# A change to a kernel

A Trainium2 kernel in raw Bass. Each change is traced through the code before it is run; then its result is given, and at the end why.

## The inputs

From the reference program:

~~~python
kernel_name = 'mk_decoder_postln_d2_seqx_r4_f53d2a'
~~~

The reference program's inputs, by name, type and shape:

~~~text
x: float32 [16, 128, 512]
ctx_2048: float32 [16, 128, 512]
pos_BxS2: int32 [16, 128]
itok_BxS_4096_4607: int32 [16, 128]
mask_BxS2_bk0: bool [16, 128]
L0_attn_A_log: float32 [512, 16]
L0_attn_x_proj_w: float32 [32, 512]
L0_attn_x_proj_b: float32 [32]
L0_attn_dt_proj_w: float32 [512, 512]
L0_attn_dt_proj_b: float32 [512]
L0_attn_out_proj_w: float32 [512, 512]
L0_attn_out_proj_b: float32 [512]
L0_xattn_Wq: float32 [2048, 512]
L0_xattn_Wk: float32 [512, 512]
L0_xattn_Wv: float32 [512, 512]
L0_xattn_Wo: float32 [512, 2048]
L0_xattn_q_norm_w: float32 [128]
L0_xattn_k_norm_w: float32 [128]
L0_ffn_W_g: float32 [2048, 512]
L0_ffn_W_u: float32 [2048, 512]
L0_ffn_W_d: float32 [512, 2048]
L1_attn_Wq: float32 [512, 512]
L1_attn_Wk: float32 [128, 512]
L1_attn_Wv: float32 [128, 512]
L1_attn_Wo: float32 [512, 512]
L1_xattn_norm_w: float32 [512]
L1_xattn_wq: float32 [512, 512]
L1_xattn_wk: float32 [512, 512]
L1_xattn_wv: float32 [512, 512]
L1_xattn_wo: float32 [512, 512]
L1_xattn_wg: float32 [512, 512]
L1_ffn_gate_w: float32 [64, 512]
L1_ffn_mask_up_w: float32 [8, 512, 8]
L1_ffn_gate_proj_w: float32 [8, 352, 512]
L1_ffn_up_proj_w: float32 [8, 352, 512]
L1_ffn_down_proj_w: float32 [8, 512, 352]
L1_ffn_inv_map: int32 [8, 8]
~~~

## The kernel

This version passes the check below. Parts that the changes do not touch are left out, as marked.

~~~python
import concourse.bass as bass
from concourse import mybir
from contextlib import ExitStack
F32 = mybir.dt.float32
BF16 = mybir.dt.bfloat16
I32 = mybir.dt.int32
U8 = mybir.dt.uint8
ALU = mybir.AluOpType
ACT = mybir.ActivationFunctionType
AX = mybir.AxisListType
P = 128
SEQS = 16
D = 512
KB = D // P
ROUND = 12582912.0
class Frame:
    def __init__(self, nc, stack):
        self.nc, self.stack = nc, stack
        free = sorted(nc.free_semaphores)
        lasting, even = 4, 54
# ... lines 21 to 27 stand in the diff
        self.identb = self.sb("identb", [P, P], BF16)
        self.neghalf = self.sb("neghalf", [P, 32], F32)
    def sb(self, name, shape, dt, stack=None):
        return (stack or self.stack).enter_context(self.nc.sbuf_tensor(name, shape, dt))
    def ps(self, name, shape, dt, stack):
        return stack.enter_context(self.nc.psum_tensor(name, shape, dt))
    def sem(self, name):
        return self.sem_stack.enter_context(self.nc.semaphore(name, next(self.numbers)))
    def clear_bank(self, b):
        self.sem_stack.close()
        self.numbers = iter(self.banks[b])
        with self.nc.Block() as block:
            @block.gpsimd
            def _(pool):
                pool.sem_clear(range(self.banks[b][0], self.banks[b][-1] + 1))
class Count:
    def __init__(self, frame, name, per=1):
        self.sem, self.per = frame.sem(name), per
    def at(self, s, n=None):
        return s * self.per + (self.per if n is None else n)
class WeightLoader:
    def __init__(self, fr, st, tag, width=2048, buffers=2, stage=None):
        self.fr = fr
        self.WIDTH, self.N = width, buffers
        self.stage = stage or [fr.sb(f"{tag}_wstage{j}", [P, self.WIDTH], F32, st)[:, :] for j in range(buffers)]
        self.loaded = [fr.sem(f"{tag}_wloaded{j}") for j in range(buffers)]
        self.high_done = fr.sem(f"{tag}_whigh")
        self.chunks = []
    def add(self, dram, high, low, func=ACT.Copy):
# ... lines 57 to 60 left out
    def sync(self, sp, low_done, first=0, last=None):
        for c, (src, _, low, _) in list(enumerate(self.chunks))[first:last]:
            if c >= self.N:
                sp.wait_ge(self.high_done, c - self.N + 1)
                sp.wait_ge(low_done, c - self.N + 1)
            sp.dma_start(self.stage[c % self.N][:, 0:src.shape[1]], src).then_inc(self.loaded[c % self.N], 16)
    def scalar(self, act, first=0, last=None):
        for c, (src, high, _, func) in list(enumerate(self.chunks))[first:last]:
# ... lines 69 to 73 left out
        for c, (src, high, low, _) in list(enumerate(self.chunks))[first:last]:
# ... lines 75 to 80 left out
def setup(fr, c_ident):
    nc = fr.nc
    loaded, made = fr.sem("setup_loaded"), fr.sem("setup_made")
    with nc.Block() as block:
        @block.sync
        def _(sp):
# ... lines 87 to 89 left out
        def _(dve):
# ... lines 91 to 93 left out
class LayerNorm:
    STEPS = 5
    def __init__(self, fr, st, tag, eps=1e-5, r=None):
        self.fr, self.eps = fr, eps
        self.r = fr.sb(f"{tag}_ln_r", [P, D], F32, st) if r is None else r
        self.stats = fr.sb(f"{tag}_ln_stats", [P, 6], F32, st)
        self.mv = fr.sb(f"{tag}_ln_mv", [P, 2], F32, st)
        self.ve = fr.sb(f"{tag}_ln_ve", [P, 1], F32, st)
        self.rstd = fr.sb(f"{tag}_ln_rstd", [P, 1], F32, st)
        self.steps = Count(fr, f"{tag}_ln_steps", self.STEPS)
        self.power = Count(fr, f"{tag}_ln_power")
        self.passed = fr.sem(f"{tag}_ln_passed")
    def vector(self, dve, s, branch, branch_free, factor=None):
        X, c = self.fr.X[:, s, :], self.steps
# ... lines 108 to 132 left out
class QuarterNorm:
    QS = SEQS // 4
    def __init__(self, fr, st, tag, eps=1e-5):
        self.fr, self.eps = fr, eps
        self.stats = fr.sb(f"{tag}_qn_stats", [P, self.QS, 6], F32, st)
        self.mv = fr.sb(f"{tag}_qn_mv", [P, self.QS, 2], F32, st)
        self.ve = fr.sb(f"{tag}_qn_ve", [P, self.QS], F32, st)
        self.rstd = fr.sb(f"{tag}_qn_rstd", [P, self.QS], F32, st)
        self.stat = Count(fr, f"{tag}_qn_stat", self.QS)
        self.aggr = Count(fr, f"{tag}_qn_aggr", 2)
        self.power = Count(fr, f"{tag}_qn_power")
        self.normed = Count(fr, f"{tag}_qn_normed", self.QS)
        self.passed = fr.sem(f"{tag}_qn_passed")
# ... lines 146 to 167 left out
class Quantizer:
    def __init__(self, fr, st, tag, least=None):
        self.fr, self.least = fr, least
        self.amax = fr.sb(f"{tag}_q_amax", [P, 1], F32, st)
        self.s = fr.sb(f"{tag}_q_s", [P, 1], F32, st)
        self.r = fr.sb(f"{tag}_q_r", [P, 1], F32, st)
        self.t = fr.sb(f"{tag}_q_t", [P, D], F32, st)
        self.q = fr.sb(f"{tag}_q_int", [P, D], BF16, st)
        self.steps = Count(fr, f"{tag}_q_steps", 6)
    def vector(self, dve, s, y, inverse):
# ... lines 178 to 187 left out
        dve.tensor_scalar(self.t[:, :], self.t[:, :], -128.0, ROUND, ALU.max, ALU.add).then_inc(c.sem, 1)
    def scalar(self, act, s):
        act.wait_ge(self.steps.sem, self.steps.at(s, 5))
        act.activation(self.q[:, :], self.t[:, :], ACT.Copy, bias=-ROUND).then_inc(self.steps.sem, 1)
def stage_ffn(fr, w_g, w_u, w_d, *next_weights):
# ... lines 193 to 196 left out
    TW = QS * P
    CW, BUFS = 1024, 5
    with ExitStack() as st:
# ... lines 200 to 211 left out
        invw = [fr.sb(f"f_invw{j}", [P, P], F32, st) for j in range(2)]
        invb = [fr.sb(f"f_invb{j}", [P, TW], F32, st) for j in range(2)]
# ... lines 214 to 219 left out
        ps_g = [fr.ps(f"f_psg{j}", [P, TW], F32, st) for j in range(2)]
# ... lines 221 to 227 stand in the diff
        power = Count(fr, "f_pow")
        y_ready = Count(fr, "f_y")
        inv_wide = Count(fr, "f_invwide")
        inv_turned = Count(fr, "f_invturned")
        inv_ready = Count(fr, "f_invready")
# ... lines 233 to 239 left out
        high = Count(fr, "f_high", HB)
# ... lines 241 to 246 stand in the diff
                chunks.append((src[:, a:a + CW], dst[:, :, :, :].rearrange("p b k n -> p (b k n)")[:, a:a + CW]))
# ... lines 248 to 250 left out
        def ahead(q, b, at):
# ... lines 252 to 257 left out
        def _(sp):
            for c, (src, _) in enumerate(chunks):
                if c >= BUFS:
                    sp.wait_ge(signed, c - BUFS + 1)
                sp.dma_start(wstage[c % BUFS], src).then_inc(w_loaded[c % BUFS], 16)
            sp.wait_ge(signed, len(chunks))
            at = 0
            for src in next_weights:
                sp.dma_start(fr.ahead[:, at:at + src.shape[1]], src).then_inc(fr.ahead_loaded, 16)
                at += src.shape[1]
        @block.gpsimd
        def _(pool):
# ... lines 270 to 292 left out
        def _(dve):
# ... lines 294 to 312 left out
            def widen(s):
                j = s % 2
                dve.wait_ge(qz[j].steps.sem, qz[j].steps.at(s // 2, 3))
                if s >= 2:
                    dve.wait_ge(inv_turned.sem, inv_turned.at(s - 2))
                dve.tensor_copy(invw[j][:, :], inv[:, s:s + 1].broadcast_to([P, P])).then_inc(inv_wide.sem, 1)
            def gate_scale(q, b):
                dve.wait_ge(g_done.sem, g_done.at(q, b + 1))
                if b == 0:
                    dve.wait_ge(inv_ready.sem, inv_ready.at(QS * q + QS - 1))
# ... lines 323 to 325 left out
                dve.tensor_tensor(gs[b % 2][:, :], ps_g[b % 2][:, :], invb[q % 2][:, :], ALU.mult).then_inc(scaled.sem, 1)
# ... lines 327 to 332 left out
                dve.tensor_tensor(prod[b % 2][:, :], ps_u[b % 2][:, :], silu[b % 2][:, :], ALU.mult).then_inc(prod_done.sem, 1)
# ... lines 334 to 339 stand in the diff
                normal(s)
# ... lines 341 to 344 left out
            for q in range(TQ):
                for b in range(HB):
# ... lines 347 to 351 left out
                    for at, step in ((-1, statistics), (0, normal), (1, quantize), (1, widen)):
                        s = ahead(q, b, at)
# ... lines 354 to 359 left out
                    if q and b in (4, 8, 12):
# ... lines 361 to 366 stand in the diff
                ln.vector_end(dve, s)
        @block.scalar
        def _(act):
# ... lines 370 to 382 left out
            def copy_inverse(s):
                act.wait_ge(inv_turned.sem, inv_turned.at(s))
# ... lines 385 to 391 stand in the diff
                if n >= 2:
                    act.wait_ge(prod_done.sem, n - 1)
                act.activation(silu[b % 2][:, :], gs[b % 2][:, :], ACT.Silu).then_inc(silu_done.sem, 1)
            def high_part(q, b):
                act.wait_ge(prod_done.sem, prod_done.at(q, b + 1))
# ... lines 397 to 402 stand in the diff
                copy_inverse(s)
                for c in ((0, 1), (2,), (3, 4), (5, 6))[s]:
                    sign(c)
            for q in range(TQ):
                for b in range(HB):
# ... lines 408 to 415 left out
                    for at, step in ((2, integers), (5, copy_q), (5, copy_inverse)):
# ... lines 417 to 422 stand in the diff
            def turn_q(s):
# ... lines 424 to 429 left out
                mm.then_inc(q_turned.sem, 1)
# ... lines 431 to 437 stand in the diff
# ... lines 438 to 463 left out
            def up_rows(b, s):
# ... lines 465 to 467 left out
                for w, out in ((sg, ps_g), (su, ps_u)):
                    for k in range(KB):
# ... lines 470 to 475 stand in the diff
                for b in range(2):
                    up_rows(b, s)
            for q in range(TQ):
                for b in range(HB):
# ... lines 480 to 483 left out
# ... lines 484 to 489 stand in the diff
def stage_moe(fr, w_router, w_sections, inv_map, expert_id, part_mask, out, scale_dram):
    nc = fr.nc
    G, E = 8, 64
    GE = E // G
    IB = 3
    I = IB * P
    R = 2 * 4 * GE
    M = 2 * R
    S = len(SECTIONS)
# ... lines 499 to 501 left out
    TW = T // TQ
# ... lines 503 to 505 left out
    RING = 4
    with ExitStack() as st:
# ... lines 508 to 526 left out
        top = fr.sb("m_top", [P, SEQS, 8], F32, st)
# ... lines 528 to 530 left out
        scale = [fr.sb(f"m_scale{j}", [P, TW], F32, st) for j in range(RING)]
# ... lines 532 to 540 left out
        bank = [fr.ps(f"m_bank{j}", [P, 512], F32, st) for j in range(8)]
# ... lines 542 to 621 left out
        def _(sp):
# ... lines 623 to 626 left out
            def next_weights(c):
# ... lines 628 to 1092 left out
def stage_xattn(fr, positions, freqs, norms, ctxT, wq, wk, wv, wo):
    nc = fr.nc
    HD, KV, GH = 128, 4, 4
# ... lines 1096 to 1139 left out
        top = fr.sb("a_top", [P, GH], F32, st)
        shift = fr.sb("a_shift", [P, GH], F32, st)
# ... lines 1142 to 1147 left out
        ps_t = [fr.ps(f"a_pst{j}", [P, 512], F32, st) for j in range(2)]
        ps_v = fr.ps("a_psv", [P, 512], F32, st)
        ps_o = fr.ps("a_pso", [P, 512], F32, st)
        wl = WeightLoader(fr, st, "a", 1024, 3, wstage)
        wlow = fr.sem("a_wlow")
        for src, h, l in ((wk, wkh[:, :, :].rearrange("p k n -> p (k n)"), wkl[:, :, :].rearrange("p k n -> p (k n)")),
                          (wq, wqh[:, :, :, :].rearrange("p g k n -> p (g k n)"), wql[:, :, :, :].rearrange("p g k n -> p (g k n)")),
                          (wv, wvh[:, :, :].rearrange("p k n -> p (k n)"), wvl[:, :, :].rearrange("p k n -> p (k n)"))):
# ... lines 1156 to 1186 left out
        topped = Count(fr, "a_topped", 4)
        shifted = Count(fr, "a_shifted", 4)
# ... lines 1189 to 1200 left out
        def turns(turn, eng):
            turn(0, 0, start=0)
            turn(1, 1, start=1)
            with eng.Fori(1, SEQS // 2 - 1) as i:
                turn(2 * i, 0)
                turn(2 * i + 1, 1)
            turn(SEQS - 2, 0, last_x=True)
            turn(SEQS - 1, 1, last=True, last_x=True)
# ... lines 1209 to 1227 left out
            def turn(s, p, start=None, last=False, last_x=False):
                for g in range(4):
                    if g == 0 and not last_x:
                        context(s + 2)
                    if start == 0 and g:
                        wl.sync(sp, wlow, first_wo + 2 * g + 1, min(first_wo + 2 * g + 3, nchunks))
                    if g and not last:
                        turn_chunk(s + 1, 2 * g - 2, 1 - p)
                        turn_chunk(s + 1, 2 * g - 1, 1 - p)
# ... lines 1237 to 1319 left out
            def turn(s, p, start=None, last=False, last_x=False):
                for g in range(4):
                    if g and not last:
                        turned_low(s + 1, 2 * g - 2)
                    if not last_x:
                        if g == 0:
                            x_copy(s + 2)
                            angles(s + 2)
                        if g == 2:
                            c_low_part(s + 2, p)
                        if g == 3:
                            tables(s + 2, p)
                    if g == 0 and start is None:
                        ln.gpsimd(pool, s - 2)
                    if g and not last:
                        turned_low(s + 1, 2 * g - 1)
                    if not last:
                        front(s + 1, g, 1 - p)
                    if start == 0:
                        wl.vector(pool, wlow, *wo_part(g))
# ... lines 1340 to 1517 left out
            def turn(s, p, start=None, last=False, last_x=False):
                for g in range(4):
                    maxima(s, g, p)
                    if g:
                        prob_low(s, g - 1)
                    elif start != 0:
                        prob_low(s - 1, 3)
                    if g == 0 and start is None:
                        end(s - 2)
                    normalize(s, g)
                    if g == 0 and not last_x:
                        x_low_part(s + 2, p)
                    if not last:
                        chunk(s + 1, 2 * g, 1 - p)
                    if g:
                        attn_low(s, g - 1)
                    elif start != 0:
                        attn_low(s - 1, 3)
                    if g == 2 and not last_x:
                        bound(s + 2)
                    if not last:
                        chunk(s + 1, 2 * g + 1, 1 - p)
                    if g == 1 and start is None:
                        ln.vector_end(dve, s - 2)
# ... lines 1542 to 1634 left out
            def turn(s, p, start=None, last=False, last_x=False):
                for g in range(4):
                    scores(s, g, p)
                    if g:
                        turn_probs(s, g - 1)
                    elif start != 0:
                        turn_probs(s - 1, 3)
                    if not last:
                        chunk(s + 1, 2 * g, 1 - p)
                    if g:
                        values(s, g - 1, p)
                    elif start != 0:
                        values(s - 1, 3, 1 - p)
                    if g == 0 and not last_x:
                        turn_x(s + 2, p)
                    if not last:
                        chunk(s + 1, 2 * g + 1, 1 - p)
                    if start == 1 and g == 0:
                        pe.wait_ge(wlow, nchunks)
                    if start != 0:
                        if g == 0 and last_x:
                            pe.wait_ge(out_read.sem, out_read.at(s - 2))
                        project(s - 1, g)
# ... lines 1658 to 1668 left out
def late(s, k):
    return not isinstance(s, int) or s >= k
# ... lines 1671 to 1677 left out
    turn(0, 0, first=True)
# ... lines 1679 to 1684 left out
def stage_ssm(fr, x_in, xT, w_dt, b_dt, w_x, b_x, w_out, b_out, a_log, bc_dram):
# ... lines 1686 to 1688 left out
    TW = QS * P
    UNITS = N * QS
    RING, LAG = 8, 5
    with ExitStack() as st:
        wl = WeightLoader(fr, st, "s", 1024, 3)
        wlow = fr.sem("s_wlow")
# ... lines 1695 to 1697 left out
        for src, (h, l) in ((w_dt, wdt), (w_x, wx), (w_out, wout)):
# ... lines 1699 to 1778 left out
        def bank(kind, q, i=0):
# ... lines 1780 to 2073 left out
        def _(pe):
# ... lines 2075 to 2188 left out
class SplitNorm:
    QS = SEQS // 4
    def __init__(self, fr, st, tag, eps=1e-5):
        self.fr, self.eps = fr, eps
        self.stats = fr.sb(f"{tag}_qn_stats", [P, self.QS, 6], F32, st)
        self.mv = fr.sb(f"{tag}_qn_mv", [P, self.QS, 2], F32, st)
        self.ve = fr.sb(f"{tag}_qn_ve", [P, self.QS], F32, st)
        self.rstd = fr.sb(f"{tag}_qn_rstd", [P, self.QS], F32, st)
        self.stat = Count(fr, f"{tag}_qn_stat", self.QS)
        self.aggr = Count(fr, f"{tag}_qn_aggr")
        self.power = Count(fr, f"{tag}_qn_power", 2)
        self.normed = Count(fr, f"{tag}_qn_normed", self.QS)
# ... lines 2201 to 2220 left out
        X = self.fr.X[:, self.QS * q + s, :]
# ... lines 2222 to 2231 left out
def groups_before(s, g):
    if isinstance(s, int):
        return 0 if s < 0 else 4 * SEQS if s >= SEQS else 4 * s + g
# ... lines 2235 to 2243 stand in the diff
        self.kd = [sb(f"{tag}_kd{j}", [P, 2, 4, key_groups, P], BF16, st) for j in range(2)]
        self.v = [sb(f"{tag}_v{j}", [P, key_groups * P], F32, st) for j in range(2)]
# ... lines 2246 to 2252 stand in the diff
        self.pT = sb(f"{tag}_pT", [P, 4 * P], F32, st)
# ... lines 2254 to 2256 left out
        self.ps_s = ps(f"{tag}_pss", [P, 512], F32, st)
        self.ps_v = ps(f"{tag}_psv", [P, 512], F32, st)
        self.diag = Count(fr, f"{tag}_diag")
        self.q_ready = Count(fr, f"{tag}_qready")
# ... lines 2261 to 2267 stand in the diff
        self.high = Count(fr, f"{tag}_high", 4)
# ... lines 2269 to 2272 left out
    def clear(self, pool, j, g):
        b = self.kd[j][:, :, :, :, :].rearrange("p x h c t -> p (x h c t)")
        n = b.shape[1] // 4
        pool.memset(b[:, g * n:(g + 1) * n], 0.0).then_inc(self.diag.sem, 1)
    def scores(self, pe, s, g, p, bias):
# ... lines 2278 to 2289 left out
        else:
            pe.wait_ge(self.other.exps.sem, self.other.exps.at(len(self.other.single) - 1))
# ... lines 2292 to 2294 left out
        mm = three(pe, out[:, :].rearrange("p (h t) -> p h t", h=4), (self.qTh[p][:, g, :], self.qTl[p][:, g, :]),
                   (self.kd[p][:, 0, :, k, :], self.kd[p][:, 1, :, k, :]), False, True)
        mm.then_inc(self.scored.sem, 1)
    def alone(self, s):
        return isinstance(s, int) and s in self.single
    def prob_of(self, s, g):
        return self.second if self.alone(s) and g % 2 else self.prob
    def scores_of(self, s, g):
        return self.other.ps_s if self.alone(s) and g % 2 else self.ps_s
# ... lines 2304 to 2327 left out
    def exponentials(self, act, s, g, p):
        act.wait_ge(self.shifted.sem, self.shifted.at(s, g + 1))
# ... lines 2330 to 2336 left out
        if g == 0 and late(s, 2):
# ... lines 2338 to 2344 stand in the diff
        act.wait_ge(self.turned.sem, self.turned.at(s, g + 1))
        if g or late(s, 1):
            act.wait_ge(self.pv.sem, self.pv.at(s, g) if g else self.pv.at(s - 1))
        if self.alone(s):
            act.activation(self.pT[:, :], self.ps_t[:, :], ACT.Copy).then_inc(self.low.sem, 1)
            act.sem_inc(self.high.sem, 1)
        else:
# ... lines 2352 to 2365 stand in the diff
        dve.wait_ge(self.high.sem, self.high.at(s, g + 1))
        dve.tensor_tensor(self.pTl.rearrange("p h t -> p (h t)"), self.ps_t[:, :],
                          self.pTh.rearrange("p h t -> p (h t)"), ALU.subtract).then_inc(self.low.sem, 1)
    def divide(self, dve, s, p):
# ... lines 2370 to 2372 left out
        dve.reciprocal(self.rtotal[:, :], self.total[p][:, :]).then_inc(self.recip.sem, 1)
        dve.wait_ge(self.recip.sem, self.recip.at(s))
        dve.tensor_tensor(self.o[:, :].rearrange("p (h d) -> p h d", h=16),
                          self.ps_v[:, :].rearrange("p (h d) -> p h d", h=16),
                          self.rtotal[:, :].unsqueeze(2).broadcast_to([P, 16, self.HW]), ALU.mult).then_inc(self.o_ready.sem, 1)
def stage_pair(fr, rope, causal, ctxT, x_q, x_k, x_v, x_o, x_g, norm, mask_row, mask_col):
    nc = fr.nc
    NQ, NK = 512, 128
    LAG = 4
    EPS = 1e-6
    with ExitStack() as st:
# ... lines 2384 to 2401 stand in the diff
        invo = fr.sb("b_invo", [P, 1], F32, st)
# ... lines 2403 to 2408 left out
        km = fr.sb("b_km", [P, NK], F32, st)
# ... lines 2410 to 2416 stand in the diff
        wl = WeightLoader(fr, st, "c", 1024, 5, [W[:, 1024 * j:1024 * (j + 1)] for j in range(5)])
        wlow = fr.sem("c_wlow")
        for n, src in (("k", x_k), ("v", x_v), ("q", x_q), ("g", x_g), ("o", x_o)):
            h, l = (fr.sb(f"c_w{n}{x}", [P, KB, D], BF16, st) for x in "hl")
            weights[n] = (h, l)
            wl.add(src, h[:, :, :].rearrange("p k n -> p (k n)"), l[:, :, :].rearrange("p k n -> p (k n)"))
        nchunks = len(wl.chunks)
# ... lines 2424 to 2442 left out
        gated = fr.sb("c_gated", [P, D], F32, st)
# ... lines 2444 to 2457 stand in the diff
        proj = Count(fr, "b_proj", 2)
# ... lines 2459 to 2493 left out
# ... lines 2494 to 2501 stand in the diff
            with eng.Fori(3, 6) as i:
                turn(2 * i, 0)
                turn(2 * i + 1, 1)
            for t in range(12, SEQS + LAG + 2):
                turn(t, t % 2)
        def weight_chunk(t, g):
            c = 4 * t + g if isinstance(t, int) else -1
            return c if 0 <= c < nchunks else None
        @block.sync
        def _(sp):
            sp.dma_start(qm[:, :], causal).then_inc(loaded, 16)
# ... lines 2513 to 2524 stand in the diff
# ... lines 2525 to 2546 left out
        def _(pool):
            pool.memset(krd[:, :], 0.0).then_inc(core.diag.sem, 1)
# ... lines 2549 to 2551 left out
            pool.wait_ge(core.diag.sem, 1)
# ... lines 2553 to 2575 left out
            def turn(t, p):
                s, m = t, t - LAG
                for g in range(4):
                    if g == 0 and live(s + 1):
                        rotate(s + 1)
                    if g == 2:
                        if live(s - 2):
                            ln.gpsimd(pool, s - 2)
                        if live(m + 2):
                            context_low(m + 2, p)
                    if g == 3:
                        if live(m - 2):
                            mln.gpsimd(pool, m - 2)
                        if live(m + 2):
                            norm_power(m + 2)
                            mask_row_of(m + 2, p)
                    c = weight_chunk(t, g)
                    if c is not None:
                        wl.vector(pool, wlow, c, c + 1)
                    if isinstance(t, int) and t in (0, 1):
                        mcore.clear(pool, t, g)
            turns(turn, pool, -2)
        @block.scalar
        def _(act):
# ... lines 2600 to 2645 left out
            def queries_high(n, j):
                act.wait_ge(mproj.sem, mproj.at(n, 2))
                act.activation(mcore.qTh[j][:, :, :].rearrange("p g t -> p (g t)"), bank[2][:, :], ACT.Copy,
                               scale=PairCore.HW ** -0.5).then_inc(mq_high.sem, 1)
# ... lines 2650 to 2654 left out
            def turn(t, p):
                s, m = t, t - LAG
                o = 1 - p
                for g in range(4):
# ... lines 2659 to 2710 left out
# ... lines 2711 to 2732 stand in the diff
# ... lines 2733 to 2737 left out
            def rotate(k, src, m, r, heads, col, part, j, done, turned):
# ... lines 2739 to 2748 left out
            def scales(k, j):
                dve.wait_ge(qx.steps.sem, qx.steps.at(k, 2))
                if late(k, 2):
                    dve.wait_ge(core.v_ready.sem, core.v_ready.at(k - 2))
                dve.tensor_scalar(sc[j][:, :], sw[:, 0:3], inv[:, j:j + 1], None, ALU.mult).then_inc(scaled.sem, 1)
# ... lines 2754 to 2758 left out
            def values(k, j):
# ... lines 2760 to 2762 left out
                dve.scalar_tensor_tensor(core.vl[j], bank[2][:, NK:2 * NK], sc[j][:, 2:3], core.vh[j],
                                         ALU.mult, ALU.subtract).then_inc(core.v_ready.sem, 1)
# ... lines 2765 to 2831 left out
            def turn(t, p):
                s, m = t, t - LAG
                o = 1 - p
                for g in range(4):
# ... lines 2836 to 2897 left out
                    if g == 2 and live(m + 1):
# ... lines 2899 to 2935 stand in the diff
            turns(turn, dve, 0)
        @block.tensor
        def _(pe):
            def edge(count, n, part=None):
                if isinstance(n, int):
                    wait_of(pe, count, n, part)
            def turn_x(n):
                pe.wait_ge(qx.steps.sem, qx.steps.at(n))
                wait_of(pe, core.k_ready, n - 1)
                out = bank[2][:, 0:256].bitcast(BF16)
                for k in range(KB):
# ... lines 2947 to 2954 stand in the diff
                for k in range(KB):
# ... lines 2956 to 2963 stand in the diff
# ... lines 2964 to 2967 left out
            def turn_query(n):
                pe.wait_ge(q_rot.sem, q_rot.at(n))
                wait_of(pe, o_low, n - LAG - 2)
# ... lines 2971 to 2974 left out
            def turn_key(n):
                pe.wait_ge(k_rot.sem, k_rot.at(n))
                pe.wait_ge(core.v_ready.sem, core.v_ready.at(n))
                wait_of(pe, mcore.q_ready, n - LAG)
# ... lines 2979 to 2981 left out
            def turn_output(s):
                pe.wait_ge(qo.steps.sem, qo.steps.at(s))
                wait_of(pe, core.q_ready, s + 2)
                edge(n_low, s + 2 - LAG)
                edge(o_low, s - LAG)
                out = bank[1][:, 0:256].bitcast(BF16)
                for k in range(KB):
# ... lines 2989 to 2996 stand in the diff
# ... lines 2997 to 3007 left out
            def weights_split(n, chunks):
                if isinstance(n, int) and n == 0:
                    pe.wait_ge(wlow, chunks)
# ... lines 3011 to 3022 left out
            def keys(n, j):
                pe.wait_ge(c_low.sem, c_low.at(n))
                wait_of(pe, ln.steps, n + LAG - 3, 1)
# ... lines 3026 to 3028 left out
            def turn_norm(n):
                pe.wait_ge(xn_ready.sem, xn_ready.at(n))
                wait_of(pe, q_mul, n + LAG)
# ... lines 3032 to 3064 left out
            def turn(t, p):
                s, m = t, t - LAG
                o = 1 - p
                for g in range(4):
# ... lines 3069 to 3110 left out
                    if live(m):
                        mcore.turn_probs(pe, m, g, core, groups_before(s, g + 1))
# ... lines 3113 to 3115 left out
                        mcore.values(pe, m - 1, 3, o)
# ... lines 3117 to 3128 stand in the diff
    def __init__(self, fr, st, tag, first, eps=1e-5):
        self.fr, self.first, self.eps = fr, first, eps
        self.stats = [fr.sb(f"{tag}_ln_stats{j}", [P, 6], F32, st) for j in range(2)]
        self.mv = [fr.sb(f"{tag}_ln_mv{j}", [P, 2], F32, st) for j in range(2)]
        self.ve = [fr.sb(f"{tag}_ln_ve{j}", [P, 1], F32, st) for j in range(2)]
        self.rstd = [fr.sb(f"{tag}_ln_rstd{j}", [P, 1], F32, st) for j in range(2)]
        self.steps = Count(fr, f"{tag}_ln_steps")
        self.stat = Count(fr, f"{tag}_ln_stat", 3)
        self.power = Count(fr, f"{tag}_ln_power")
# ... lines 3138 to 3153 left out
        X = self.fr.X[:, self.first + t, :]
        dve.tensor_scalar(X, X, self.mv[j][:, 0:1], self.rstd[j][:, 0:1], ALU.subtract, ALU.mult).then_inc(self.steps.sem, 1)
class PairQuantizer(Quantizer):
    def vector(self, dve, s, y, inverse):
        c = self.steps
        dve.tensor_reduce(self.amax[:, :], y, AX.X, ALU.max, apply_absolute_value=True).then_inc(c.sem, 1)
# ... lines 3160 to 3162 left out
        dve.reciprocal(self.s[:, :], inverse).then_inc(c.sem, 1)
# ... lines 3164 to 3264 left out
def decoder_program(nc, arrays, out):
# ... lines 3266 to 3269 left out
    with ExitStack() as stack:
        fr = Frame(nc, stack)
        setup(fr, arrays["c_ident"])
        with ExitStack() as lent:
            for n, name in enumerate(ORDER):
                stage, operands = STAGES[name]
# ... lines 3276 to 3281 stand in the diff
def kernel(**inputs):
# ... lines 3283 to 3289 stand in the diff
        host[f"in_{name}_dram"] = a
        arrays[name] = nc.dram_tensor(f"in_{name}_dram", a.shape, mybir.dt.from_np(a.dtype), kind="ExternalInput").ap()
# ... lines 3292 to 3295 left out
~~~

## The check

Each version is built for the chip and then run in the instruction-level simulator with its race detector on. The run must end, and the outputs must be finite and agree with the reference within bounds. A version can fail by a data race, a semaphore race, a deadlock, NaN or inf, wrong values, a read of memory that it has not written, or a refusal by the build. The simulator fills memory that was never written with NaN and refuses most reads of bytes that still belong to an earlier tile.

## Change 1, to the kernel above

~~~diff
--- before.py
+++ after.py
@@ -21,7 +21,7 @@
         self.banks = [free[lasting:lasting + even], free[lasting + even:]]
         self.numbers = iter(free[:lasting - 1])
         self.ahead_loaded = stack.enter_context(nc.semaphore("ahead_loaded", free[lasting - 1]))
-        self.ahead = None
+        self.ahead, self.ahead_int, self.ahead_scale = None, None, None
         self.sem_stack = stack.enter_context(ExitStack())
         self.X = self.sb("X", [P, SEQS, D], F32)
         self.ident = self.sb("ident", [P, P], F32)
@@ -221,7 +221,14 @@
         ps_u = [fr.ps(f"f_psu{j}", [P, TW], F32, st) for j in range(2)]
         ps_o = [fr.ps(f"f_pso{j}", [P, D], F32, st) for j in range(2)]
         ps_q = fr.ps("f_psq", [P, D], BF16, st)
-        ps_i = fr.ps("f_psi", [P, P], F32, st)
+        ps_i = fr.ps("f_psi", [P, 2 * P], F32, st)
+        ones = fr.sb("f_ones", [P, P], F32, st)
+        wsum = fr.sb("f_wsum", [P, 2, 4], F32, st)
+        rsw = fr.sb("f_rsw", [P, 4], F32, st)
+        sizes = [src.shape[1] for src in next_weights]
+        starts = [sum(sizes[:n]) for n in range(4)]
+        pieces = [(0, 0, 0, 1024), (0, 1, 1024, 2048), (1, 0, starts[1], starts[2]), (2, 0, starts[2], starts[3]),
+                  (3, 0, starts[3], starts[3] + 1024), (3, 1, starts[3] + 1024, starts[3] + 2048)]
         w_loaded = [fr.sem(f"f_wloaded{j}") for j in range(BUFS)]
         signed = fr.sem("f_signed")
         stat_steps = Count(fr, "f_stat", 3)
@@ -241,6 +248,12 @@
         low = Count(fr, "f_low", HB)
         down = Count(fr, "f_down")
         out_read = Count(fr, "f_outread")
+        w_summed = fr.sem("f_wsummed")
+        w_total = fr.sem("f_wtotal")
+        w_scale = fr.sem("f_wscale")
+        w_clip = fr.sem("f_wclip")
+        w_round = fr.sem("f_wround")
+        w_int = fr.sem("f_wint")
         chunks = []
         for a in range(0, KB * H, CW):
             for src, dst in ((w_g, sg), (w_u, su)):
@@ -334,6 +347,24 @@
             def end(s):
                 dve.wait_ge(down.sem, down.at(s))
                 ln.vector(dve, s, ps_o[s % 2][:, :], out_read.sem, inv[:, s:s + 1])
+            def weight_scales():
+                dve.wait_ge(w_total, 1)
+                for k in range(4):
+                    ins = dve.tensor_scalar(fr.ahead_scale[:, k:k + 1], ps_i[:, P + k:P + k + 1], 1.0 / (sizes[k] * P), 1e-5, ALU.mult, ALU.add)
+                ins.then_inc(w_scale, 1)
+                dve.wait_ge(w_scale, 1)
+                dve.reciprocal(rsw[:, :], fr.ahead_scale[:, :]).then_inc(w_scale, 1)
+                dve.wait_ge(w_scale, 2)
+                dve.tensor_scalar(fr.ahead_scale[:, 0:1], fr.ahead_scale[:, 0:1], PairCore.HW ** -0.5, None, ALU.mult).then_inc(w_scale, 1)
+            def weight_clip(n):
+                k, _, a, z = pieces[n]
+                dve.tensor_scalar(fr.ahead[:, a:z], fr.ahead[:, a:z], rsw[:, k:k + 1], 1.0, ALU.mult, ALU.min).then_inc(w_clip, 1)
+            def weight_round(n):
+                _, _, a, z = pieces[n]
+                dve.wait_ge(w_clip, n + 1)
+                dve.tensor_scalar(fr.ahead[:, a:z], fr.ahead[:, a:z], -1.0, ROUND, ALU.max, ALU.add).then_inc(w_round, 1)
+            dve.memset(ones[:, :], 1.0).then_inc(w_summed, 1)
+            dve.memset(wsum[:, :, :], 0.0).then_inc(w_summed, 1)
             statistics(0)
             statistics(1)
             for s in range(QS):
@@ -361,6 +392,12 @@
                         end(QS * (q - 1) + b // 4 - 1)
                     if q and b in (7, 11, 15):
                         ln.vector_end(dve, QS * (q - 1) + (b - 7) // 4)
+                    if q == 2 and b == 14:
+                        weight_scales()
+                    if q == 3 and b in (1, 2, 5, 6, 9, 10):
+                        weight_clip((1, 2, 5, 6, 9, 10).index(b))
+                    if q == 3 and b in (2, 3, 6, 8, 10, 11):
+                        weight_round((2, 3, 6, 8, 10, 11).index(b))
             product(TQ - 1, HB - 1)
             for s in range(QS * (TQ - 1) - 1, SEQS):
                 end(s)
@@ -385,7 +422,7 @@
                 q, r = s // QS, s % QS
                 if q >= 2:
                     act.wait_ge(scaled.sem, scaled.at(q - 2))
-                act.activation(invb[q % 2][:, r * P:(r + 1) * P], ps_i[:, :], ACT.Copy).then_inc(inv_ready.sem, 1)
+                act.activation(invb[q % 2][:, r * P:(r + 1) * P], ps_i[:, 0:P], ACT.Copy).then_inc(inv_ready.sem, 1)
             def gate(q, b):
                 act.wait_ge(scaled.sem, scaled.at(q, b + 1))
                 n = HB * q + b
@@ -397,6 +434,18 @@
                 if q >= 2 and b == 0:
                     act.wait_ge(down.sem, down.at(QS * (q - 1) - 1))
                 act.activation(pTh[q % 2][:, b, :], prod[b % 2][:, :], ACT.Copy).then_inc(high.sem, 1)
+            def weight_sum(n):
+                k, half, a, z = pieces[n]
+                if n == 0:
+                    act.wait_ge(fr.ahead_loaded, 64)
+                    act.wait_ge(w_summed, 2)
+                act.activation(fr.ahead_int[:, a:z], fr.ahead[:, a:z], ACT.Abs, accum_out=wsum[:, half, k:k + 1]).then_inc(w_summed, 1)
+            def weight_int(n):
+                _, _, a, z = pieces[n]
+                act.wait_ge(w_round, n + 1)
+                if n == 0:
+                    act.wait_ge(w_summed, 2 + len(pieces))
+                act.activation(fr.ahead_int[:, a:z], fr.ahead[:, a:z], ACT.Copy, bias=-ROUND).then_inc(w_int, 1)
             for s in range(QS):
                 integers(s)
                 copy_q(s)
@@ -417,6 +466,10 @@
                         s = ahead(q, b, at)
                         if s is not None:
                             step(s)
+                    if q == 2 and b % 2 == 0 and b // 2 < len(pieces):
+                        weight_sum(b // 2)
+                    if q == 3 and b in (3, 4, 7, 9, 11, 12):
+                        weight_int((3, 4, 7, 9, 11, 12).index(b))
             high_part(TQ - 1, HB - 1)
         @block.tensor
         def _(pe):
@@ -431,7 +484,7 @@
                 pe.wait_ge(inv_wide.sem, inv_wide.at(s))
                 if s:
                     pe.wait_ge(inv_ready.sem, inv_ready.at(s - 1))
-                pe.transpose(ps_i[:, :], invw[j][:, :], fr.ident[:, :]).then_inc(inv_turned.sem, 1)
+                pe.transpose(ps_i[:, 0:P], invw[j][:, :], fr.ident[:, :]).then_inc(inv_turned.sem, 1)
             def up(q, b):
                 n = HB * q + b
                 if b == 0:
@@ -470,6 +523,11 @@
                         mm = pe.matmul(out[b][:, cols], w[:, b, k, :], qT[0][:, k, cols], start=k == 0, stop=k == KB - 1)
                     if s == QS - 1:
                         mm.then_inc((g_done if w is sg else u_done).sem, 1)
+            def weight_totals():
+                pe.wait_ge(w_summed, 2 + len(pieces))
+                for half in range(2):
+                    mm = pe.matmul(ps_i[:, P:P + 4], ones[:, :], wsum[:, half, :], start=half == 0, stop=half == 1)
+                mm.then_inc(w_total, 1)
             for s in range(QS):
                 turn_q(s)
                 pe.wait_ge(qT_ready.sem, qT_ready.at(s))
@@ -484,6 +542,8 @@
                     s = ahead(q, b, 4)
                     if s is not None:
                         turn_q(s)
+                    if q == 2 and b == 13:
+                        weight_totals()
             for s in range(QS * (TQ - 1), SEQS):
                 for part in range(4):
                     project(s, part)
@@ -2235,9 +2295,9 @@
     return s * 4 + g
 class PairCore:
     GH, HW = 4, 32
-    def __init__(self, fr, st, tag, key_groups, scale, ps_t, key_count, single):
+    def __init__(self, fr, st, tag, key_groups, ps_t, key_count, single):
         self.single, self.second, self.other = single, None, None
-        self.fr, self.KG, self.SCALE, self.ps_t = fr, key_groups, scale, ps_t
+        self.fr, self.KG, self.ps_t = fr, key_groups, ps_t
         sb, ps = fr.sb, fr.ps
         self.qTh = [sb(f"{tag}_qTh{j}", [P, 4, P], BF16, st) for j in range(2)]
         self.qTl = [sb(f"{tag}_qTl{j}", [P, 4, P], BF16, st) for j in range(2)]
@@ -2246,7 +2306,6 @@
         self.vh = [v[:, :].bitcast(BF16)[:, 0:key_groups * P] for v in self.v]
         self.vl = [v[:, :].bitcast(BF16)[:, key_groups * P:2 * key_groups * P] for v in self.v]
         self.prob = sb(f"{tag}_prob", [P, 4, P], F32, st)
-        self.top = sb(f"{tag}_top", [P, 4], F32, st)
         self.shift = [sb(f"{tag}_shift{j}", [P, 4], F32, st) for j in range(2)]
         self.total = [sb(f"{tag}_total{j}", [P, 16], F32, st) for j in range(2)]
         self.rtotal = sb(f"{tag}_rtotal", [P, 16], F32, st)
@@ -2261,7 +2320,6 @@
         self.k_ready = Count(fr, f"{tag}_kready", key_count)
         self.v_ready = Count(fr, f"{tag}_vready")
         self.scored = Count(fr, f"{tag}_scored", 4)
-        self.topped = Count(fr, f"{tag}_topped", 4)
         self.shifted = Count(fr, f"{tag}_shifted", 4)
         self.exps = Count(fr, f"{tag}_exps", 4)
         self.turned = Count(fr, f"{tag}_turned", 4)
@@ -2338,7 +2396,7 @@
             act.wait_ge(self.recip.sem, self.recip.at(s - 2))
         for h in range(4):
             e = act.activation(self.prob_of(s, g)[:, h, :], self.scores_of(s, g)[:, h * P:(h + 1) * P], ACT.Exp,
-                               bias=self.shift[g % 2][:, h:h + 1], scale=self.SCALE,
+                               bias=self.shift[g % 2][:, h:h + 1],
                                accum_out=self.total[p][:, 4 * g + h:4 * g + h + 1])
         e.then_inc(self.exps.sem, 1)
     def high_part(self, act, s, g):
@@ -2352,14 +2410,10 @@
             act.activation(self.pTh.rearrange("p h t -> p (h t)"), self.ps_t[:, :], ACT.Copy).then_inc(self.high.sem, 1)
     def maxima(self, dve, s, g):
         dve.wait_ge(self.scored.sem, self.scored.at(s, g + 1))
-        if g or late(s, 1):
-            dve.wait_ge(self.shifted.sem, self.shifted.at(s, g) if g else self.shifted.at(s - 1))
-        dve.tensor_reduce(self.top[:, :], self.scores_of(s, g)[:, :].rearrange("p (h t) -> p h t", h=4), AX.X,
-                          ALU.max).then_inc(self.topped.sem, 1)
-        dve.wait_ge(self.topped.sem, self.topped.at(s, g + 1))
         if g >= 2 or late(s, 1):
             dve.wait_ge(self.exps.sem, self.exps.at(s, g - 1) if g >= 2 else self.exps.at(s - 1, g + 3))
-        dve.tensor_scalar(self.shift[g % 2][:, :], self.top[:, :], -self.SCALE, None, ALU.mult).then_inc(self.shifted.sem, 1)
+        dve.tensor_reduce(self.shift[g % 2][:, :], self.scores_of(s, g)[:, :].rearrange("p (h t) -> p h t", h=4), AX.X,
+                          ALU.max, negate=True).then_inc(self.shifted.sem, 1)
     def low_part(self, dve, s, g):
         if self.alone(s):
             return
@@ -2384,18 +2438,13 @@
         ps_t = fr.ps("b_pst", [P, 512], F32, st)
         bank = [fr.ps(f"b_bank{j}", [P, 512], F32, st) for j in range(3)]
         ln = LayerNorm(fr, st, "b")
-        core = PairCore(fr, st, "b", 1, PairCore.HW ** -0.5, ps_t, 1, range(0, LAG))
+        core = PairCore(fr, st, "b", 1, ps_t, 1, range(0, LAG))
         qx, qo = PairQuantizer(fr, st, "b", 1e-5), PairQuantizer(fr, st, "bo", 1e-5)
         sizes = [KB * NQ, KB * NK, KB * NK, KB * D]
         starts = [sum(sizes[:n]) for n in range(4)]
         W = fr.ahead
-        assert W.shape[1] == sum(sizes)
-        Wi = fr.sb("b_wi", [P, sum(sizes)], BF16, st)
+        Wi, sw = fr.ahead_int, fr.ahead_scale
         wq, wk, wv, wo = (Wi[:, a:a + n].rearrange("p (k n) -> p k n", k=KB) for a, n in zip(starts, sizes))
-        ones = fr.sb("b_ones", [P, P], F32, st)
-        wsum = fr.sb("b_wsum", [P, 4], F32, st)
-        sw = fr.sb("b_sw", [P, 4], F32, st)
-        rsw = fr.sb("b_rsw", [P, 4], F32, st)
         table = fr.sb("b_table", [P, 2, NQ], F32, st)
         mask = fr.sb("b_mask", [P, 512], BF16, st)
         inv = fr.sb("b_inv", [P, 2], F32, st)
@@ -2410,7 +2459,7 @@
         kr = fr.sb("b_kr", [P, NK], F32, st)
         krd = fr.sb("b_krd", [P, 4 * (P + 32)], F32, st)
         mln = LayerNorm(fr, st, "c")
-        mcore = PairCore(fr, st, "c", 4, 1.0, ps_t, 64, range(SEQS - LAG, SEQS))
+        mcore = PairCore(fr, st, "c", 4, ps_t, 64, range(SEQS - LAG, SEQS))
         core.second, mcore.second = mcore.prob, core.prob
         core.other, mcore.other = mcore, core
         weights = {}
@@ -2444,14 +2493,6 @@
         oTh = fr.sb("c_oTh", [P, KB * P], BF16, st)
         oTl = fr.sb("c_oTl", [P, KB * P], BF16, st)
         loaded = fr.sem("b_loaded")
-        wsummed = fr.sem("b_wsummed")
-        wtotal = fr.sem("b_wtotal")
-        wo_summed = fr.sem("b_wosummed")
-        wo_total = fr.sem("b_wototal")
-        wscale = fr.sem("b_wscale")
-        wclip = fr.sem("b_wclip")
-        wround = fr.sem("b_wround")
-        wdone = fr.sem("b_wdone")
         mask_done = fr.sem("b_maskdone")
         x_turned = Count(fr, "b_xturned")
         xT_ready = Count(fr, "b_xTready")
@@ -2494,8 +2535,6 @@
         mout_done = Count(fr, "c_out")
         out_gated = Count(fr, "c_outgated")
         block = st.enter_context(nc.Block())
-        pieces = [(0, 0, sizes[0] // 2), (0, sizes[0] // 2, sizes[0]), (1, starts[1], starts[2]), (2, starts[2], starts[3]),
-                  (3, starts[3], starts[3] + sizes[3])]
         def turns(turn, eng, first):
             for t in range(first, 6):
                 turn(t, t % 2)
@@ -2513,12 +2552,7 @@
             sp.dma_start(table[:, :, :].rearrange("p a n -> p (a n)"), rope).then_inc(loaded, 16)
             for dst, src in ((xn[0:1, :].bitcast(I32), mask_row), (mcol_i[:, :], mask_col), (normw[:, :], norm)):
                 sp.dma_start(dst, src).then_inc(loaded, 16)
-            sp.wait_ge(wdone, 2)
-            wl.sync(sp, wlow, 0, 2)
-            sp.wait_ge(wdone, 4)
-            wl.sync(sp, wlow, 2, 3)
-            sp.wait_ge(wdone, 5)
-            wl.sync(sp, wlow, 3)
+            wl.sync(sp, wlow)
             def context(s):
                 if late(s, 1):
                     sp.wait_ge(c_high.sem, c_high.at(s - 1))
@@ -2711,22 +2745,7 @@
                     c = weight_chunk(t, g)
                     if c is not None:
                         wl.scalar(act, c, c + 1)
-            def weight_int(n):
-                _, a, b = pieces[n]
-                act.wait_ge(wround, n + 1)
-                act.activation(Wi[:, a:b], W[:, a:b], ACT.Copy, bias=-ROUND).then_inc(wdone, 1)
-            act.wait_ge(fr.ahead_loaded, 64)
-            for k in (1, 2):
-                a, b = starts[k], starts[k + 1]
-                act.activation(Wi[:, a:b], W[:, a:b], ACT.Abs, accum_out=wsum[:, k:k + 1]).then_inc(wsummed, 1)
-            turn(-2, 0)
-            _, a, b = pieces[4]
-            act.activation(Wi[:, a:b], W[:, a:b], ACT.Abs, accum_out=wsum[:, 3:4]).then_inc(wo_summed, 1)
-            for n in range(4):
-                weight_int(n)
-            turn(-1, 1)
-            weight_int(4)
-            turns(turn, act, 0)
+            turns(turn, act, -2)
         @block.vector
         def _(dve):
             def quantize_x(k, j):
@@ -2899,37 +2918,14 @@
                         memory_values(m + 1, o)
                     if g == 3 and live(m + 2):
                         norm_apply(m + 2)
-            def weight_round(n):
-                k, a, b = pieces[n]
-                dve.tensor_scalar(W[:, a:b], W[:, a:b], rsw[:, k:k + 1], 1.0, ALU.mult, ALU.min).then_inc(wclip, 1)
-                dve.wait_ge(wclip, n + 1)
-                dve.tensor_scalar(W[:, a:b], W[:, a:b], -1.0, ROUND, ALU.max, ALU.add).then_inc(wround, 1)
             quantize_x(0, 0)
-            dve.memset(ones[:, :], 1.0).then_inc(wsummed, 1)
             turn(-2, 0)
-            dve.wait_ge(fr.ahead_loaded, 64)
-            dve.tensor_reduce(wsum[:, 0:1], W[:, 0:sizes[0]], AX.X, ALU.add, apply_absolute_value=True).then_inc(wsummed, 1)
-            dve.wait_ge(wtotal, 1)
-            for k in range(3):
-                ins = dve.tensor_scalar(sw[:, k:k + 1], bank[1][:, k:k + 1], 1.0 / (sizes[k] * P), 1e-5, ALU.mult, ALU.add)
-            ins.then_inc(wscale, 1)
-            dve.wait_ge(wscale, 1)
-            dve.reciprocal(rsw[:, 0:3], sw[:, 0:3]).then_inc(wscale, 1)
             scales(0, 0)
-            dve.wait_ge(wscale, 2)
-            for n in range(4):
-                weight_round(n)
             dve.wait_ge(loaded, 80)
             dve.tensor_copy(mask[:, :], qm[:, :]).then_inc(mask_done, 1)
             dve.wait_ge(mask_done, 1)
             quantize_x(1, 1)
             turn(-1, 1)
-            dve.wait_ge(wo_total, 1)
-            dve.tensor_scalar(sw[:, 3:4], mcore.ps_v[:, 0:1], 1.0 / (sizes[3] * P), 1e-5, ALU.mult, ALU.add).then_inc(wscale, 1)
-            dve.wait_ge(wscale, 3)
-            dve.reciprocal(rsw[:, 3:4], sw[:, 3:4]).then_inc(wscale, 1)
-            dve.wait_ge(wscale, 4)
-            weight_round(4)
             dve.tensor_copy(mcol[:, :], mcol_i[:, :].bitcast(U8)).then_inc(masks, 1)
             dve.tensor_scalar(mrow[:, :, :].rearrange("p s t -> p (s t)"), xn[0:1, :].bitcast(U8), 1e30, -1e30,
                               ALU.mult, ALU.add).then_inc(masks, 4)
@@ -2947,8 +2943,6 @@
                     mm = pe.transpose(out[:, k * P:(k + 1) * P], qx.q[:, k * P:(k + 1) * P], fr.identb[:, :])
                 mm.then_inc(x_turned.sem, 1)
             def project_queries(n, j):
-                if isinstance(n, int) and n == 0:
-                    pe.wait_ge(wdone, 2)
                 pe.wait_ge(xT_ready.sem, xT_ready.at(n))
                 if late(n, 3):
                     pe.wait_ge(oT_ready.sem, oT_ready.at(n - 3))
@@ -2956,8 +2950,6 @@
                     mm = pe.matmul(bank[1][:, :], xT[j][:, k, :], wq[:, k, :], start=(k == 0), stop=(k == KB - 1))
                 mm.then_inc(proj.sem, 1)
             def project_keys(n, j):
-                if isinstance(n, int) and n == 0:
-                    pe.wait_ge(wdone, 4)
                 wait_of(pe, g_tanh, n - LAG - 1)
                 if late(n, 1):
                     pe.wait_ge(core.k_ready.sem, core.k_ready.at(n - 1))
@@ -2989,8 +2981,6 @@
                     mm = pe.transpose(out[:, k * P:(k + 1) * P], qo.q[:, k * P:(k + 1) * P], fr.identb[:, :])
                 mm.then_inc(o_turned.sem, 1)
             def branch(s):
-                if isinstance(s, int) and s == 0:
-                    pe.wait_ge(wdone, 5)
                 pe.wait_ge(oT_ready.sem, oT_ready.at(s))
                 wait_of(pe, out_gated, s - LAG)
                 edge(mcore.v_ready, s + 2 - LAG)
@@ -3117,12 +3107,8 @@
                     if g == 0 and live(m + 1):
                         turn_norm(m + 1)
             turn(-2, 0)
-            pe.wait_ge(wsummed, 4)
-            pe.matmul(bank[1][:, 0:3], ones[:, :], wsum[:, 0:3], start=True, stop=True).then_inc(wtotal, 1)
             turn(-1, 1)
             pe.wait_ge(mcore.diag.sem, 4)
-            pe.wait_ge(wo_summed, 1)
-            pe.matmul(mcore.ps_v[:, 0:1], ones[:, :], wsum[:, 3:4], start=True, stop=True).then_inc(wo_total, 1)
             turns(turn, pe, 0)
 class TailNorm:
     STEPS = 4
@@ -3276,6 +3262,8 @@
                 fr.clear_bank(n % 2)
                 if name == "ffn":
                     fr.ahead = fr.sb("ahead", [P, 5 * 1024], F32, lent)
+                    fr.ahead_int = fr.sb("ahead_int", [P, 5 * 1024], BF16, lent)
+                    fr.ahead_scale = fr.sb("ahead_scale", [P, 4], F32, lent)
                 stage(fr, *[arrays[n] for n in operands], *scratch.get(name, []))
                 if name == "pair":
                     lent.close()
@@ -3283,7 +3271,7 @@
     import numpy as np
     import concourse.bacc as bacc
     from concourse.bass_utils import run_bass_kernel_spmd
-    nc = bacc.Bacc("TRN2", target_bir_lowering=False, num_devices=1)
+    nc = bacc.Bacc("TRN2", target_bir_lowering=False, num_devices=1, dynamic_dma_scratch_size=1024)
     host, arrays = {}, {}
     for name, array in layout(inputs).items():
         a = np.ascontiguousarray(array)
~~~

### Trace

1. Hunks in order.
- Frame: new fields `ahead_int`, `ahead_scale`.
- ffn allocations: `ps_i` grows to [P, 256] F32; new `ones`, `wsum` [P,2,4], `rsw`, six `pieces`.
- Six new semaphores `w_summed` to `w_int`.
- ffn DVE: `weight_scales`, `weight_clip`, `weight_round`, two memsets; calls at q=2,b=14 and q=3.
- `copy_inverse` reads `ps_i[:, 0:P]`.
- ffn ACT: `weight_sum`, `weight_int`; calls at q=2 and q=3.
- PE transpose writes `ps_i[:, 0:P]`; `weight_totals` writes `ps_i[:, P:P+4]` at q=2,b=13.
- PairCore: `SCALE`, `top`, `topped` removed; Exp without scale; `maxima` becomes one negated reduce.
- stage_pair: `Wi`, `sw` taken from the frame; eight semaphores and all weight quantisation removed; `wl.sync(sp, wlow)` unconditioned; `wdone` waits removed on PE.
- decoder_program: `ahead_int` [P,5120] BF16, `ahead_scale` [P,4].
- `dynamic_dma_scratch_size=1024`.

2. PSUM space. ffn holds ps_g×2, ps_u×2, ps_o×2 (six banks of 2 KiB), ps_q (1 KiB), ps_i now 1 KiB. At most eight banks. The totals in columns 128..131 lie in the same tensor and the same 2 KiB bank as the inverse transposes in columns 0..127, on all 128 partitions.

3. SBUF space. ffn grows by 10240 bytes plus about 600; the scratch shrinks. Pair swaps `b_wi` for `ahead_int` of equal size. The ffn allocations are left out, so no total can be formed.

4. Pieces. Sizes 2048, 512, 512, 2048; starts 0, 2048, 2560, 3072. Pieces: 0:1024, 1024:2048, 2048:2560, 2560:3072, 3072:4096, 4096:5120. They cover 5120 columns. `wsum[:, 1, 1:3]` is written only by the memset to 0, so the second matmul adds zero for k=1,2.

5. `w_summed`. Two DVE memsets give 2, ACT waits `w_summed >= 2` at n=0 before any increment of its own, and six sums at b=0,2,...,10 give 8. PE waits `2 + len(pieces)` = 8, the full count. `ahead_loaded >= 64` is four DMAs of 16, the full count. Both waits have one meaning.

6. Cycles at q=2. ACT sums finish at b=10, PE waits at b=13, DVE waits `w_total` at b=14. PE reaches the end of b=13 needing only DVE work from b<=13. At q=3: clip n at b=1,2,5,6,9,10; round n at 2,3,6,8,10,11; int n at 3,4,7,9,11,12. Each producer comes in an earlier b than its consumer, so no cycle forms.

7. Does `weight_clip(0)` read `rsw` unordered? The reciprocal increments `w_scale` to 2, and `dve.wait_ge(w_scale, 2)` follows it on the DVE queue before q=3. That line closes it. The clip overwrites `fr.ahead` after ACT's Abs reads: Abs → `w_summed` 8 → matmul → `w_total` → DVE wait. `weight_int` overwrites `ahead_int` after the wait on `w_summed` 8, and reads `ahead` after `w_round >= n+1`.

8. The last rescale of `ahead_scale[:, 0:1]` waits `w_scale >= 2`, so it follows the reciprocal's read. Its consumers are in the next stage.

9. The shared bank. Accessors of the `ps_i` bank are now: PE transposes for row s, ACT `copy_inverse(s)` reads, PE `weight_totals` writes, DVE `weight_scales` reads. The Trainium skill, page "PSUM — Partial Sum Buffer", states that two engines on one bank × quadrant collide even on disjoint columns, reads against reads included, and that guards go by bank. The old pair is guarded by `inv_turned` and `inv_ready`. The new pair has only `w_summed` and `w_total`.

10. PE side. `weight_totals` waits only for `w_summed >= 8`, which orders it after ACT's Abs at b=10. During q=2 the look-ahead handles four rows of quarter 3: `turn_q` at `ahead(q, b, 4)` on PE, `copy_inverse` at offset 5 on ACT. The body of `ahead` is left out. Four rows share sixteen b values, with offsets -1..5. If the spacing is 3 from b=1 (offset -1 at b=0), row r turns at b=5+3r and is copied at 6+3r: copies at 6, 9, 12, 15, turns at 5, 8, 11, 14. If the spacing is 3 from some other base the copies still fall near b=12 and b=15.

11. Does an ACT copy at b=12 precede the matmul at the end of b=13? `up(2,13)` must wait for `ps_g[1]`/`ps_u[1]` to be free, that is the product of b=11, which depends on silu at b=11 or 12 on ACT. `up(2, 13)` therefore learns about ACT only up to about gate(11). A copy issued at ACT's b=12 is later in the queue than that, and no printed wait on `inv_ready` stands in `weight_totals`. A turn of the next row before the matmul would carry `inv_ready.at(s - 1)`, but then its own copy, one b later, would be concurrent with the matmul or with the DVE read.

12. DVE side. `weight_scales` runs at the end of DVE's b=14 and reads columns 128..131 after `w_total`. A PE transpose into `ps_i[:, 0:P]` at b=14 waits for `inv_wide` and `inv_ready`; nothing ties it to `w_scale`. `widen` is at offset 1, three b earlier, so that wait does not follow `weight_scales`. An ACT copy at b=14 or 15 waits for `inv_turned` only. With turns ending at b=10 (spacing 2), these accesses would be clear; the placement decides, and the printed lines hold no guard by bank.

13. Accumulation flags. `start=half == 0` clears the bits of the bank; both matmuls are consecutive on PE with no transpose between. The transposes do not accumulate across instructions. A later transpose leaves the data in columns 128..131 intact.

14. `maxima`. The removed waits guarded `top`, which is gone. The write to `shift[g % 2]` keeps its wait on `exps`: g=2 waits at(s,1), the exp of g=0; g=0 waits at(s-1,3), the exp of g=2. The reduce's PSUM read finishes before `shifted`, which ACT awaits before its exp. PE's next write to the score bank follows `exps`, per lines left out. `negate=True` on `tensor_reduce`: the Trainium skill does not say.

15. Scale. `sw[:, 0]` now carries 32**-0.5 while `rsw` was taken before, so integer weights are unchanged and queries are scaled through `sc[j][:, 0]`. The mask bias is no longer multiplied by 0.177, which matters little for large negative values. mcore already had scale 1.0.

16. Pair removals. `W` serves as staging from the start; its last ffn reader, `weight_int(5)`, ends inside the ffn block, ahead of the `clear_bank` block. The removed `wtotal` chain guarded `bank[1]` and `mcore.ps_v` against the removed reads only. `wl.scalar` chunks start at t=0 and wait on their own load semaphores. Pair loses nine or ten semaphores, ffn gains six; the ffn count is not printed in full.

17. Weighing. Counts, cycles and values close. The open item is the bank of `ps_i`: two new accessors with no wait linking them to the transpose and copy traffic that runs through q=2. Whether incidental ordering covers them depends on `ahead`. With offsets reaching 5 and four rows, the last turn and copy probably land at b=13 to 15, where the matmul and the DVE read sit. The forecast is a PSUM bank conflict; a build refusal for space ranks below it.

Verdict before the run: it fails with a data race (chance of passing: 42 in 100).

### Result

The version failed with a data race.

~~~text
PsumBankConflict: PSUM bank conflict (core 0): Activation READ(f_psi) and the earlier DVE READ(f_psi) both use PSUM bank 7, partitions 0-31, and nothing orders them: the earlier instruction is DVE instruction #1955 and engine Activation is only synchronized with DVE instructions through #1951.
Prior Instruction I-12962 : DVE TensorScalarPtr out=[dt.float32@ahead_scale_set+3:[[4, 128], [1, 1]]] in=[dt.float32@f_psi_set+131:[[256, 128], [1, 1]], 0.000003814697265625, 0.00001] op0=AluOpType.mult reverse0=False op1=AluOpType.add reverse1=False apply_transpose=False is_tensor_scalar_addr=False is_scalar_tensor_tensor=False is_tensor_tensor_scan=False negate_second_output=False  update:S[f_wscale]++1
Current Instruction I-13653 : ACT Activation wait:S[f_scaled]>=32 out=[dt.float32@f_invb1_set+384:[[512, 128], [1, 128]]] in=[dt.float32@f_psi_set:[[256, 128], [1, 128]], 0, 1, 0] func=ActivationFunctionType.Copy  update:S[f_invready]++1
~~~

## Trying a fix

Step 12 holds: DVE #1955 reads `ps_i` column 131; ACT's row-15 copy into `f_invb1` knows DVE only through #1951. The repair must separate totals from inverse traffic, covering step 11's PE pair too: wait for the last copy, then write and read in quarter 3.

~~~diff
--- before.py
+++ after.py
@@ -393,5 +393,5 @@
                     if q and b in (7, 11, 15):
                         ln.vector_end(dve, QS * (q - 1) + (b - 7) // 4)
-                    if q == 2 and b == 14:
+                    if q == 3 and b == 1:
                         weight_scales()
                     if q == 3 and b in (1, 2, 5, 6, 9, 10):
@@ -526,4 +526,5 @@
             def weight_totals():
                 pe.wait_ge(w_summed, 2 + len(pieces))
+                pe.wait_ge(inv_ready.sem, inv_ready.at(SEQS - 1))
                 for half in range(2):
                     mm = pe.matmul(ps_i[:, P:P + 4], ones[:, :], wsum[:, half, :], start=half == 0, stop=half == 1)
@@ -543,5 +544,5 @@
                     if s is not None:
                         turn_q(s)
-                    if q == 2 and b == 13:
+                    if q == 3 and b == 0:
                         weight_totals()
             for s in range(QS * (TQ - 1), SEQS):
~~~

`inv_ready.at(15)` is 16, so all inverse copies and transposes precede the totals, and `w_total` carries that order to DVE. Scales still precede `weight_clip(0)` at b=1. PE keeps its lead of one b over DVE, so a deadlock over left-out `up` waits is unlikely. The larger risk is a second fault in the pair stage, whose prologue lost many waits that may have ordered its PSUM banks. Chance of passing: 77 in 100.

The patched version passed the check.

The run confirms that the patched order passes; it was not run on a chip. The patch cures the fault: the wait puts the last inverse copy before the totals, and `w_total` carries that to DVE. Neither move was tested alone. The scales now come in the same b as `weight_clip(0)`, so their lead over the first clip is given up. That `up` waits allow this rested on left-out lines. The run showed no fault in the pair stage.

## Why change 1 failed

The deciding rule is in the message and in the Trainium skill, "PSUM — Partial Sum Buffer": two engines on one bank × quadrant collide, read against read and on disjoint columns too. In the passing kernel the printed accessors of `ps_i` were PE and ACT alone, chained by `inv_turned` and `inv_ready`. That page says an overlap on a chip raises `PSUM_COLLISION` and returns wrong data (not run).

The trace in hindsight. Steps 9 and 12 decided it: step 12 names the ACT copy that no wait ties to `weight_scales`. One detail there is false: the copy "waits for `inv_turned` only"; it also waits on `scaled.at(q - 2)` = 32, which ends with quarter 1 and does not reach `weight_scales`. Steps 10 to 12 rested on guessed spacings of the left-out `ahead`; the message settles that row 15's copy is unordered with the DVE read. The other doubt, in step 11, matmul against copy, is not named by the message, so the run does not show it to be a fault; the patched version orders it by the `inv_ready` wait. The space doubt of step 3 is settled: the build went through.

To carry over. When a change puts a second result into a PSUM bank that is in use, list every engine that touches the same 32-partition quadrants of that bank, reads included and whatever the columns. Then find a chain of waits between each new access and the other engines' old accesses, up to their last trip.
